# Attention probability-times-V path: the last diagonal block of each chunk moved to a plain fp32 product, with the supporting buffers, constants and counts reworked

A Trainium2 kernel in raw Bass, reviewed for correctness before it was run.

## The reference

~~~python
import numpy as np
import jax
import jax.numpy as jnp
def _softmax(x, axis=-1):
    return jax.nn.softmax(x, axis=axis)
def _gelu(x):
    return jax.nn.gelu(x, approximate=True)
def _silu(x):
    return jax.nn.silu(x)
def _sigmoid(x):
    return jax.nn.sigmoid(x)
def _layernorm(x, axis=-1, eps=1e-05):
    m = jnp.mean(x, axis=axis, keepdims=True)
    v = jnp.var(x, axis=axis, keepdims=True)
    return (x - m) / jnp.sqrt(v + eps)
def _scatter_add(tgt, idx, src, axis=0):
    return tgt.at[idx].add(src)
def _segment_sum(src, seg, n):
    return jax.ops.segment_sum(src, seg, n)
kernel_name = 'mk_seq_preln_d1_jaxref_r8_ea5418'
def setup_inputs(seed: int=0):
    np.random.seed(seed)
    _w = jnp.asarray
    def _L0_attn_setup():
        import jax, jax.numpy as jnp
        import numpy as np
        key = jax.random.key(seed)
        ks = jax.random.split(key, 5)
        B, S, D = (1, 512, 256)
        H, Dh = (16, 128)
        scale = 1.0 / np.sqrt(D).astype(np.float32)
        return {'x': jax.random.normal(ks[0], (B, S, D), dtype=jnp.float32), 'W_K': jax.random.normal(ks[1], (H, Dh, D), dtype=jnp.float32) * scale, 'W_Q': jax.random.normal(ks[2], (H, Dh, D), dtype=jnp.float32) * scale, 'W_V': jax.random.normal(ks[3], (H, Dh, D), dtype=jnp.float32) * scale, 'W_O': jax.random.normal(ks[4], (D, H * Dh), dtype=jnp.float32) * scale}
    _L0_attn_in = _L0_attn_setup()
    def _L0_ffn_setup():
        import jax, jax.numpy as jnp
        import numpy as np
        E = 32
        G = 8
        TOPK_GROUP = 4
        K = 8
        SCALE = 2.5
        H = 256
        I = 128
        SI = 256
        def _route(x, router_weight, bias):
            T = x.shape[0]
            logits = jnp.einsum('th,eh->te', x.astype(jnp.float32), router_weight.astype(jnp.float32))
            scores = jax.nn.sigmoid(logits)
            sc = scores + bias
            grp = sc.reshape(T, G, E // G)
            group_scores = jax.lax.top_k(grp, 2)[0].sum(-1)
            gidx = jax.lax.top_k(group_scores, TOPK_GROUP)[1]
            gmask = jnp.zeros((T, G), sc.dtype).at[jnp.arange(T)[:, None], gidx].set(1.0)
            smask = jnp.repeat(gmask, E // G, axis=1)
            sc_masked = jnp.where(smask > 0, sc, 0.0)
            topk_idx = jax.lax.top_k(sc_masked, K)[1]
            topk_w = jnp.take_along_axis(scores, topk_idx, axis=1)
            topk_w = topk_w / (topk_w.sum(-1, keepdims=True) + 1e-20)
            topk_w = topk_w * SCALE
            return (topk_idx, topk_w)
        key = jax.random.key(seed)
        ks = jax.random.split(key, 9)
        B, S = (2, 256)
        std = 0.02
        return {'hidden_states': jax.random.normal(ks[0], (B, S, H), jnp.float32), 'router_weight': jax.random.normal(ks[1], (E, H), jnp.float32) * std, 'e_score_correction_bias': jnp.zeros((E,), jnp.float32), 'gate_proj': jax.random.normal(ks[2], (E, I, H), jnp.float32) * std, 'up_proj': jax.random.normal(ks[3], (E, I, H), jnp.float32) * std, 'down_proj': jax.random.normal(ks[4], (E, H, I), jnp.float32) * std, 'shared_gate': jax.random.normal(ks[5], (SI, H), jnp.float32) * std, 'shared_up': jax.random.normal(ks[6], (SI, H), jnp.float32) * std, 'shared_down': jax.random.normal(ks[7], (H, SI), jnp.float32) * std}
    _L0_ffn_in = _L0_ffn_setup()
    _d = {'L0_attn_x': _L0_attn_in['x'], 'L0_attn_W_K': _L0_attn_in['W_K'], 'L0_attn_W_Q': _L0_attn_in['W_Q'], 'L0_attn_W_V': _L0_attn_in['W_V'], 'L0_attn_W_O': _L0_attn_in['W_O'], 'L0_ffn_router_weight': _L0_ffn_in['router_weight'], 'L0_ffn_e_score_correction_bias': _L0_ffn_in['e_score_correction_bias'], 'L0_ffn_gate_proj': _L0_ffn_in['gate_proj'], 'L0_ffn_up_proj': _L0_ffn_in['up_proj'], 'L0_ffn_down_proj': _L0_ffn_in['down_proj'], 'L0_ffn_shared_gate': _L0_ffn_in['shared_gate'], 'L0_ffn_shared_up': _L0_ffn_in['shared_up'], 'L0_ffn_shared_down': _L0_ffn_in['shared_down']}
    _x0 = _d['L0_attn_x']
    _d['L0_attn_x'] = jax.random.normal(jax.random.fold_in(jax.random.key(seed), 1), (2, 1024, 256), dtype=_x0.dtype)
    del _x0
    return _d
def reference(L0_attn_x, L0_attn_W_K, L0_attn_W_Q, L0_attn_W_V, L0_attn_W_O, L0_ffn_router_weight, L0_ffn_e_score_correction_bias, L0_ffn_gate_proj, L0_ffn_up_proj, L0_ffn_down_proj, L0_ffn_shared_gate, L0_ffn_shared_up, L0_ffn_shared_down):
    def _L0_attn_ref(x, W_K, W_Q, W_V, W_O):
        import jax, jax.numpy as jnp
        import numpy as np
        b, pos, d_model = x.shape
        d_head = W_K.shape[1]
        k = jnp.einsum('ihd,bpd->biph', W_K, x)
        q = jnp.einsum('ihd,bpd->biph', W_Q, x)
        v = jnp.einsum('ihd,bpd->biph', W_V, x)
        scores = jnp.einsum('biph,biqh->biqp', k, q)
        mask = jnp.tril(jnp.ones((pos, pos), dtype=x.dtype))
        masked = scores * mask - jnp.float32(10000000000.0) * (1.0 - mask)
        attn = jax.nn.softmax(masked / jnp.sqrt(jnp.float32(d_head)), axis=-1)
        z = jnp.einsum('biqp,biph->biqh', attn, v)
        z_flat = jnp.transpose(z, (0, 2, 1, 3)).reshape(b, pos, -1)
        out = jnp.einsum('df,bqf->bqd', W_O, z_flat)
        return out
    def _L0_ffn_ref(hidden_states, router_weight, e_score_correction_bias, gate_proj, up_proj, down_proj, shared_gate, shared_up, shared_down):
        import jax, jax.numpy as jnp
        import numpy as np
        E = 32
        G = 8
        TOPK_GROUP = 4
        K = 8
        SCALE = 2.5
        H = 256
        I = 128
        SI = 256
        def _route(x, router_weight, bias):
            T = x.shape[0]
            logits = jnp.einsum('th,eh->te', x.astype(jnp.float32), router_weight.astype(jnp.float32))
            scores = jax.nn.sigmoid(logits)
            sc = scores + bias
            grp = sc.reshape(T, G, E // G)
            group_scores = jax.lax.top_k(grp, 2)[0].sum(-1)
            gidx = jax.lax.top_k(group_scores, TOPK_GROUP)[1]
            gmask = jnp.zeros((T, G), sc.dtype).at[jnp.arange(T)[:, None], gidx].set(1.0)
            smask = jnp.repeat(gmask, E // G, axis=1)
            sc_masked = jnp.where(smask > 0, sc, 0.0)
            topk_idx = jax.lax.top_k(sc_masked, K)[1]
            topk_w = jnp.take_along_axis(scores, topk_idx, axis=1)
            topk_w = topk_w / (topk_w.sum(-1, keepdims=True) + 1e-20)
            topk_w = topk_w * SCALE
            return (topk_idx, topk_w)
        B, S, Hd = hidden_states.shape
        x = hidden_states.reshape(-1, Hd)
        T = x.shape[0]
        topk_idx, topk_w = _route(x, router_weight, e_score_correction_bias)
        topk_w = topk_w.astype(x.dtype)
        coeff = jnp.zeros((T, E), x.dtype).at[jnp.arange(T)[:, None], topk_idx].add(topk_w)
        def body(acc, ws):
            g, u, d, c = ws
            h = jax.nn.silu(x @ g.T) * (x @ u.T)
            return (acc + c[:, None] * (h @ d.T), None)
        out, _ = jax.lax.scan(body, jnp.zeros_like(x), (gate_proj, up_proj, down_proj, coeff.T))
        shared = jax.nn.silu(x @ shared_gate.T) * (x @ shared_up.T) @ shared_down.T
        return (out + shared).reshape(B, S, Hd)
    x = L0_attn_x
    x = x + _L0_attn_ref(_layernorm(x, axis=-1), L0_attn_W_K, L0_attn_W_Q, L0_attn_W_V, L0_attn_W_O)
    x = x + _L0_ffn_ref(_layernorm(x, axis=-1), L0_ffn_router_weight, L0_ffn_e_score_correction_bias, L0_ffn_gate_proj, L0_ffn_up_proj, L0_ffn_down_proj, L0_ffn_shared_gate, L0_ffn_shared_up, L0_ffn_shared_down)
    return x
_drawn_inputs = setup_inputs
def setup_inputs(seed=0):
    import zlib
    import numpy as np
    out = dict(_drawn_inputs(seed))
    spreads = {'L0_ffn_e_score_correction_bias': (0.0, 0.8)}
    factors = {'L0_ffn_router_weight': 8.0,
     'L0_ffn_gate_proj': 5.846,
     'L0_ffn_up_proj': 5.78,
     'L0_ffn_down_proj': 5.789,
     'L0_ffn_shared_gate': 3.684,
     'L0_ffn_shared_up': 3.647,
     'L0_ffn_shared_down': 3.64}
    for name, (base, spread) in spreads.items():
        noise = np.random.default_rng([zlib.crc32(name.encode()), seed]).standard_normal(out[name].shape)
        drawn = base * np.exp(spread * noise) if base else spread * noise
        out[name] = jnp.asarray(drawn.astype(out[name].dtype))
    for name, factor in factors.items():
        out[name] = (out[name] * factor).astype(out[name].dtype)
    return out
~~~

## The kernel before

This version passed the check below.

Parts that the change does not touch are left out, as marked.

~~~python
import concourse.bass as bass
import numpy as np
from concourse import mybir
from contextlib import ExitStack
F32 = mybir.dt.float32
F32R = mybir.dt.float32r
BF16 = mybir.dt.bfloat16
ALU = mybir.AluOpType
ACT = mybir.ActivationFunctionType
AX = mybir.AxisListType
P = 128
B, S, D = 2, 1024, 256
H, DH = 16, 128
E, I, SI = 32, 128, 256
G, TOPG, TOPK = 8, 4, 8
SCALE = 2.5
EPS = 1e-5
MASKED = -1.0e30
NEVER = -3.0e38
ND = D // P
NT = S // P
NQ = 512
NC = S // NQ
BC = NQ // P
PAIRS = H // 2
EX = E + SI // I
PAIR = """
# ... lines 28 to 32 left out
START = """
# ... lines 34 to 36 left out
MIDDLE = """
# ... lines 38 to 43 left out
ROUTE = """
# ... lines 45 to 50 left out
LAST = """
# ... lines 52 to 58 left out
PROJ = [(1, "q", 0), (1, "k", 0), (1, "q", 1), (1, "k", 1),
        (0, "q", 0), (0, "k", 0), (0, "q", 1), (0, "k", 1)] + [(None, "v", n) for n in range(NT // 2)]
NX = len(PROJ)
X_OWN = 4
ROWS = 2 * NT
TRS = 2 * (BC + NT)
BANKED = TRS + 2 * 2 * NC
NP = B * PAIRS
STATS, APPLY = 2 * BC + 1, BC + 4
TILES = 96
PT = TILES // 2
WORD = 16
BIG = 16384.0
GU = 2 * ND * I
RING, WC = 8, 2 * GU
PRE, WITH_PRE = 6, 5
PRE_LAST = EX - PRE * WITH_PRE
NEWTON = range(NC, B * NC + 2)
NS = B * NT
NTASK = NS + B * PT
LEAD, DEALT_BEHIND = 4, (26, 34, 42, 50)
NSH = SI // I
TAIL = 36
COMBINE = NT + PT + 6
LAST_ROUTED = NT + B * PT - 1
BY_DVE = 5
BY_PE = NT - BY_DVE
ADDS = NT * TOPK + BY_DVE * TOPK
YQ, XQ, GATHERS = 4, 4, 60
SCATTER_FROM, GATHER_FROM = 15, 15 + NT * TOPK // 2
# ... lines 89 to 97 left out
TASKS = dealt()
# ... lines 99 to 136 left out
START, PAIR, MIDDLE = items(START), items(PAIR), items(MIDDLE)
ROUTE, LAST = items(ROUTE), items(LAST) + after_attention()
SLOTS = woven(PAIR, [("G", 0, n) for n in range(10)] + [("K", 0, 0), ("Q", 0, 0)])
DISPATCH = woven(PAIR, [("K", 0, n) for n in range(1, 7)] + [("J", 0, 0), ("Z", 0, 0)]
                 + [("K", 0, n) for n in range(7, 19)])
def flat(t):
    return t[:, :, :].rearrange("p a b -> p (a b)")
def walk(order):
# ... lines 145 to 165 left out
RUNS = runs()
X_ROUTE, X_SLOTS, X_DISPATCH, X_LAST = RUNS[2][3], RUNS[3][3], RUNS[4][3], RUNS[-1][3]
# ... lines 168 to 193 left out
def build(nc, ctx, x, w_a, w_b, w_o, router, bias, experts, out):
    def sb(name, shape, dt=F32, until=ctx):
        return until.enter_context(nc.sbuf_tensor(name, shape, dt))
    def sem(name):
        return ctx.enter_context(nc.semaphore("s_" + name))
    ws = nc.dram_tensor("ws", [EX, P, 2 * GU], F32, kind="Internal").ap()
    xs = [nc.dram_tensor(f"xs_{b}", [TILES * P, D], F32, kind="Internal").ap() for b in range(B)]
# ... lines 201 to 217 left out
    score, biased = sb("score", [P, NT, E]), sb("biased", [P, NT, E])
    pair_a, pair_b, group = sb("pair_a", [P, NT, G]), sb("pair_b", [P, NT, G]), sb("group", [P, NT, G])
    rank, kept = sb("rank", [P, NT, G]), sb("kept", [P, NT, G])
    best, taken = sb("best", [P, NT, 8]), sb("taken", [P, NT, E])
    total, inv_total = sb("total", [P, NT]), sb("inv_total", [P, NT])
    coeff = sb("coeff", [P, NT, E])
    below, thr = sb("below", [P, E, E], BF16), sb("thr", [P, NT])
    tri, ones = sb("tri", [P, P], BF16), sb("ones", [P, P], BF16)
    chosen, seen = sb("chosen", [P, NT, E], BF16), sb("seen", [P, NT + 1, E], BF16)
    slots = [sb(f"slots{b}", [P, NT, TOPK], mybir.dt.int32) for b in range(B)]
    ck = [sb(f"ck{b}", [P, NT, TOPK]) for b in range(B)]
    tiles, base, end = sb("tiles", [P, E]), sb("base", [P, E]), sb("end", [P, E])
    number_int = sb("number_int", [1, TILES], mybir.dt.int32)[:, :]
    number, owner = sb("number", [1, TILES]), sb("owner", [1, TILES])
    need = [sb(f"need{b}", [1, TOPK], mybir.dt.int32) for b in range(B)]
    owners = [sb(f"owners{b}", [1, TILES // WORD], mybir.dt.int32) for b in range(B)]
    bit, gain = sb("bit", [1, TILES]), sb("gain", [1, TILES])
    bits = sb("bits", [1, TILES // WORD])
    ends = [sb(f"ends{b}", [1, E], mybir.dt.int32) for b in range(B)]
    expT_b1, counts_b1 = raw_a[0:E, :], raw_b[:, 0:(NT + 1) * E]
    with ExitStack() as attention:
        prob = [sb(f"prob{c}", [P, BC, NQ * (c + 1)], F32, attention) for c in range(NC)]
        pT_hi = [sb(f"pT_hi{n}", [P, NQ], F32R, attention) for n in range(3)]
        pT_lo = [sb(f"pT_lo{n}", [P, NQ], F32R, attention) for n in range(3)]
        split_to = [sb(f"split_to{n}", [P, 2 * GU + 2 * D], F32R, attention) for n in range(2)]
        raw = [sb(f"raw{n}", [P, GU + D], F32, attention) for n in range(2)]
        v_hi = [sb(f"v_hi{a}", [P, NT, DH], F32R, attention) for a in range(2)]
        v_lo = [sb(f"v_lo{a}", [P, NT, DH], F32R, attention) for a in range(2)]
        v_raw = sb("v_raw", [P, NT, DH], F32, attention)
        q_hi = [sb(f"q_hi{a}", [P, S], F32R, attention) for a in range(2)]
        q_lo = [sb(f"q_lo{a}", [P, S], F32R, attention) for a in range(2)]
        k_hi = [sb(f"k_hi{a}", [P, S], F32R, attention) for a in range(2)]
        k_lo = [sb(f"k_lo{a}", [P, S], F32R, attention) for a in range(2)]
        b_hi, b_lo = [sb(w, [P, 512], F32R, attention) for w in ("b_hi", "b_lo")]
        raw_o = sb("raw_o", [P, 2, D], F32, attention)
        o_hi = [sb(f"o_hi{a}", [P, D], F32R, attention) for a in range(2)]
        o_lo = [sb(f"o_lo{a}", [P, D], F32R, attention) for a in range(2)]
        pL_hi, pL_lo = [sb(w, [P, 2 * P], F32R, attention) for w in ("pL_hi", "pL_lo")]
        z_hi, z_lo = [sb(w, [P, NQ], F32R, attention) for w in ("z_hi", "z_lo")]
    with ExitStack() as routing:
        sb("below_split", [P, 6 * S + 6 * NQ], F32, routing)
        room_b0 = [sb(f"room{n}", [P, S], F32, routing) for n in range(3)]
        counts_b0 = sb("counts", [P, (NT + 1) * E], F32, routing)
        expT_b0 = sb("expT", [E, S], F32, routing)
    ring_cols = sb("ring", [P, RING * WC], F32R)
    above_ring = sb("above_ring", [P, 4 * D])
    shared_gu = [sb(f"shared_gu{n}", [P, 2 * GU], F32R)[:, :] for n in range(NSH)]
    shared_down = [sb(f"shared_down{n}", [P, D])[:, :] for n in range(NSH)]
    down_cols = sb("ring_down", [P, RING * D])
    ring_down = [down_cols[:, n * D:(n + 1) * D] for n in range(RING)]
# ... lines 268 to 290 left out
    ps_s = [ctx.enter_context(nc.psum_tensor(f"ps_s{n}", [P, S], F32)) for n in range(2)]
    ps_t = [ctx.enter_context(nc.psum_tensor(f"ps_t{n}", [P, NQ], F32)) for n in range(2)]
    ps_z = ctx.enter_context(nc.psum_tensor("ps_z", [P, NQ], F32))
    ps_x = ctx.enter_context(nc.psum_tensor("ps_x", [P, NQ], F32))
# ... lines 295 to 318 left out
    s_xq, s_xT, s_xs_hi, s_xs_lo = [sem(f"xq{n}") for n in range(XQ)], sem("xT"), sem("xs_hi"), sem("xs_lo")
    s_gu, s_silu, s_h = sem("gu"), sem("silu"), sem("h")
    s_hT, s_hT_out = sem("hT"), sem("hT_out")
    s_y, s_y_out, s_y_add = sem("y"), sem("y_out"), sem("y_add")
    s_y_shared, s_shared = sem("y_shared"), sem("shared")
    s_ys = [sem(f"ys{n}") for n in range(YQ)]
    s_yg, s_acc = [sem(f"yg{n}") for n in range(GATHERS)], sem("acc")
    s_diagonal, s_sum = sem("diagonal"), sem("sum")
    s_need = sem("need")
    s_out = [sem(f"out{b}") for b in range(B)]
    EXP0, BANK0, PV0, X0, O0 = 2, 2, 3, 1, 1
    WS0, YS0 = 16, 16
    CONSTS = 25 + WORD
    X_SCORES = [X0 + x_before + count_of(order, ("M", b, 0)) + 1
                for b, (order, x_before) in enumerate([(ROUTE, X_ROUTE), (LAST, X_LAST)])]
    X_RANKS = [X0 + x_before + count_of(order, ("Q", b, 0)) + 1
               for b, (order, x_before) in enumerate([(SLOTS, X_SLOTS), (LAST, X_LAST)])]
    X_NEED = [X0 + x_before + count_of(order, ("Z", b, 0)) + 1
              for b, (order, x_before) in enumerate([(DISPATCH, X_DISPATCH), (LAST, X_LAST)])]
    X_TOKENS = X0 + X_LAST + count_of(LAST, ("Y", 2 * NC - 1, ND - 1)) + 1
    def done(g):
        what, b, i = TASKS[g]
        return (s_y, 2 * (b * PT + i) + 2) if what == "m" else (s_y_shared, b * NT + i + 1)
    def y_done(b, t):
        return b * TILES + t
    block = ctx.enter_context(nc.Block())
    @block.sync
    def _(sp):
# ... lines 347 to 353 left out
        for n in range(2):
            sp.dma_start(raw[n][:, 0:GU], experts[n][:, 0:GU]).then_inc(s_raw[n], 16)
            sp.sem_inc(s_ws[n], WS0)
        sp.wait_ge(s_const, CONSTS)
        def store_split(e, p, k, last):
            sp.wait_ge(s_pre, p * PRE + k + 1)
            sp.dma_start(ws[e], split_to[k % 2][:, 0:2 * GU].bitcast(F32)).then_inc(s_ws[k % 2], 16)
            if not last:
                sp.dma_start(raw[k % 2][:, 0:GU], experts[e + 2][:, 0:GU]).then_inc(s_raw[k % 2], 16)
        def pair(p, now, then, count, fill):
            sp.wait_ge(s_a, 2 * (p + 1))
            if then is not None:
# ... lines 366 to 403 left out
        for n in range(NSH):
            sp.dma_start(shared_gu[n].bitcast(F32), ws[E + n]).then_inc(s_shared, 16)
            sp.dma_start(shared_down[n], experts[E + n][:, GU:]).then_inc(s_shared, 16)
        sp.wait_ge(s_pv, PV0 + NP * TRS)
        for e in range(E):
            if e >= RING:
# ... lines 410 to 433 left out
    def _(pool):
# ... lines 435 to 446 left out
        for signal in s_ys:
            pool.sem_inc(signal, YS0)
        def split(hi, lo, src, count, done):
            pool.tensor_tensor(hi, src, zero[:, 0:1].to_broadcast([P, src.shape[-1]]),
                               ALU.add).then_inc(s_pool, 1)
            pool.wait_ge(s_pool, count + 1)
            pool.tensor_tensor(lo, src, hi.bitcast(F32), ALU.subtract).then_inc(done, 1)
        def power(q):
            pool.wait_ge(s_stats, (q + 1) * STATS)
# ... lines 456 to 460 left out
            pool.wait_ge(s_apply, apply_count(q - 1))
            pool.wait_ge(s_pow, own + 1)
            pool.tensor_tensor(tmp[:, k, :], inv[:, k, :], inv[:, k, :], ALU.mult).then_inc(s_pow, 1)
            pool.wait_ge(s_pow, own + 2)
            pool.tensor_tensor(tmp2[:, k, :], tmp[:, k, :], var[:, k, :], ALU.mult).then_inc(s_pow, 1)
            pool.wait_ge(s_pow, own + 3)
            pool.tensor_scalar(tmp[:, k, :], tmp2[:, k, :], -0.5, 1.5, ALU.mult, ALU.add).then_inc(s_pow, 1)
            pool.wait_ge(s_pow, own + 4)
            pool.tensor_tensor(scale[:, k, :], inv[:, k, :], tmp[:, k, :], ALU.mult).then_inc(s_pow, 1)
        def split_a(count):
            for part in range(2):
                at = slice(part * 512, (part + 1) * 512)
                split(a_hi[:, at], a_lo[:, at], raw_a[:, at], count + part, s_a)
        power(0)
        power(1)
        pool.wait_ge(s_apply, APPLY - BC)
        pool.wait_ge(s_raw_a, 16)
        split_a(0)
        pool.wait_ge(s_raw_b, 16)
        split(b_hi[:, :], b_lo[:, :], raw_b[:, :], 2, s_b)
        pool.wait_ge(s_raw_o[0], 16)
        split(o_hi[0][:, :], o_lo[0][:, :], raw_o[:, 0, :], 3, s_o[0])
        pool.wait_ge(s_in, 32)
        split(flat(rw_hi), flat(rw_lo), flat(rw), 4, s_router)
        pool.memset(pL_hi[:, 0:P].bitcast(F32), 0.0).then_inc(s_const, 1)
        pool.memset(pL_lo[:, 0:P].bitcast(F32), 0.0).then_inc(s_const, 1)
        pool.memset(flat(taken), 0.0).then_inc(s_const, 1)
        pool.memset(ones[:, :], 1.0).then_inc(s_const, 1)
        pool.memset(seen[:, 0, :], 0.0).then_inc(s_const, 1)
        pool.memset(tri[:, :], 1.0).then_inc(s_const, 1)
        pool.memset(below[:, :, :], 1.0).then_inc(s_const, 1)
        pool.memset(earlier[:, :, :], 1.0).then_inc(s_const, 1)
        pool.memset(gain[:, :], 0.0).then_inc(s_const, 1)
        for i in range(WORD):
            pool.memset(bit[:, :].rearrange("p (w i) -> p w i", i=WORD)[:, :, i],
                        float(2 ** (4 + i)) if i else 0.0).then_inc(s_const, 1)
        pool.iota(number_int, pattern=[[1, TILES]], base=0, channel_multiplier=0).then_inc(s_const, 1)
        pool.iota(thr_int, pattern=[[P, NT]], base=0, channel_multiplier=0).then_inc(s_const, 1)
        pool.wait_ge(s_const, 18 + 1 + WORD)
        pool.tensor_copy(number[:, :], number_int).then_inc(s_const, 1)
        pool.tensor_copy(thr[:, 1:], thr_int[:, 1:]).then_inc(s_const, 1)
        pool.memset(thr[:, 0:1], -1.0).then_inc(s_const, 1)
        pool.affine_select(out=tri[:, :], in_=tri[:, :], compare_op=ALU.is_gt, fill=0.0,
                           base=0, pattern=[[1, P]], channel_multiplier=-1).then_inc(s_const, 1)
        pool.affine_select(out=below[:, :, :], in_=below[:, :, :], compare_op=ALU.is_gt, fill=0.0,
                           base=0, pattern=[[1, E], [-1, E]], channel_multiplier=0).then_inc(s_const, 1)
        pool.affine_select(out=earlier[:, :, :], in_=earlier[:, :, :], compare_op=ALU.is_gt, fill=0.0,
                           base=0, pattern=[[1, G], [-1, G]], channel_multiplier=0).then_inc(s_const, 1)
        def split_v1(p, count, x_before):
            pool.wait_ge(s_x_free, x_before + X0)
            pool.wait_ge(s_pv, PV0 + p * TRS)
            split(flat(v_hi[1]), flat(v_lo[1]), flat(v_raw), count, s_v1)
        def split_o1(p, count):
            pool.wait_ge(s_raw_o[1], 16 * p + 16)
            pool.wait_ge(s_bank, p * BANKED + 1)
            split(o_hi[1][:, :], o_lo[1][:, :], raw_o[:, 1, :], count, s_o[1])
        def pre_split(p, k, count):
            pool.wait_ge(s_raw[k % 2], 16 * (PRE // 2 * p + k // 2) + 16)
            pool.wait_ge(s_ws[k % 2], 16 * (PRE // 2 * p + k // 2) + WS0)
            split(split_to[k % 2][:, 0:GU], split_to[k % 2][:, GU:2 * GU], raw[k % 2][:, 0:GU], count, s_pre)
        def scatter(b, i):
            t, k = divmod(i, TOPK)
            pool.indirect_dma_start(
                xs[b], bass.IndirectOffsetOnAxis(ap=slots[b][:, t, k:k + 1], axis=0),
                xn[:, t, :], None).then_inc(s_xs[b], 16)
        def paced_scatters(p, values, done):
            for n, v in enumerate(values):
                pool.wait_ge(s_pv, PV0 + p * TRS + v)
                scatter(0, (p - PAIRS - 3) * 16 + done + n)
        def pair(b, p, order, x_before):
            early = b == 0
            looped = not isinstance(p, int)
            own = PRE if looped and early else PRE_LAST * (not looped and p == WITH_PRE)
            n = (6 + PRE) * p + 5 if own else 6 * p + 5 + EX
            if order is not LAST:
                pool.wait_ge(s_raw_a, 16 * p + 32)
                pool.wait_ge(s_x, x_before)
                split_a(n)
                n += 2
                if order is MIDDLE:
                    power(2)
                    power(3)
                elif order is ROUTE:
                    power(4)
                    power(5)
                if own:
                    pre_split(p, 0, n)
                    n += 1
            split_v1(p, n, x_before)
            split_o1(p, n + 1)
            n += 2
            for k in range(1, min(own, 3)):
                pre_split(p, k, n)
                n += 1
            if order is LAST:
                return
            dispatching = not early and p >= PAIRS + 3
            if dispatching:
                if p == PAIRS + 3:
                    pool.wait_ge(s_slots, 1)
                    pool.wait_ge(s_zeroed, 16 * B * PAIRS)
                paced_scatters(p, range(1, 4), 0)
            pool.wait_ge(s_raw_b, 16 * p + 32)
# ... lines 564 to 567 left out
            pool.wait_ge(s_raw_o[0], 16 * p + 32)
            pool.wait_ge(s_pv, PV0 + p * TRS + t_count(2, 0) + 1)
            split(o_hi[0][:, :], o_lo[0][:, :], raw_o[:, 0, :], n + 1, s_o[0])
            n += 2
# ... lines 572 to 608 left out
    def _(pe):
        pe.sem_inc(s_pv, PV0)
        pe.wait_ge(s_const, 8)
        def three(to, w_hi, w_lo, m_hi, m_lo, start, stop, joins=False):
            pe.matmul(to, w_hi, m_hi, start=start, stop=False, skip_group_check=joins)
            pe.matmul(to, w_hi, m_lo, start=False, stop=False, skip_group_check=joins)
# ... lines 615 to 655 left out
                last = three(to[:, k0:k1], q_hi[a][:, q], q_lo[a][:, q], k_hi[a][:, k0:k1],
                             k_lo[a][:, k0:k1], not diagonal, True, diagonal)
            last.then_inc(s_scores, 1)
        def transpose(c, n, bank, use, rows):
            pe.wait_ge(s_bank_free, use + BANK0 - 1)
            pe.wait_ge(s_exp, rows + EXP0)
            for j in range(max(n - c * BC, 0), BC):
                last = pe.transpose(bank[:, j * P:(j + 1) * P], prob[c][:, j, n * P:(n + 1) * P],
                                    ident[:, :])
            last.then_inc(s_bank, 1)
        def times_v(a, c, n, t, t_use):
            pe.wait_ge(s_bank_free, t_use + BANK0 + 1)
            diag = max(n - c * BC, 0)
            if diag == BC - 1:
                m_hi, m_lo, q0 = pL_hi[:, :], pL_lo[:, :], (BC - 2) * P
            else:
                q0 = diag * P
                m_hi, m_lo = pT_hi[t % 3][:, q0:], pT_lo[t % 3][:, q0:]
            three(ps_z[:, q0:], v_hi[a][:, n, :], v_lo[a][:, n, :], m_hi, m_lo, n == 0,
                  n == (c + 1) * BC - 1).then_inc(s_pv, 1)
        def project_out(a, n, bank, use, chunk, weights):
            pe.wait_ge(s_bank_free, use + BANK0 - 1)
            pe.wait_ge(s_z_lo, chunk)
            pe.wait_ge(s_o[a], weights)
            for j in range(2):
                q = slice((2 * n + j) * P, (2 * n + j + 1) * P)
                last = three(bank[:, j * D:(j + 1) * D], z_hi[:, q], z_lo[:, q],
                             o_hi[a][:, :], o_lo[a][:, :], True, True)
            last.then_inc(s_bank, 1)
        def attend(kind, k, n, m, p, order, x_before):
            a, c = k // 2, k % 2
            if kind == "R":
# ... lines 688 to 694 left out
            elif kind == "V":
                if a == 1 and n == 0:
                    pe.wait_ge(s_v1, p + 1)
                times_v(a, c, n, m, p * BANKED + count_of(order, ("T", k, n)))
            elif kind == "W":
                project_out(a, n, ps_t[m % 2], p * BANKED + m, p * 4 + k + 1,
                            p + 1 if a == 0 else p + 1 + O0)
        def logits(b, c, to):
            at = slice(b * S + c * NQ, b * S + (c + 1) * NQ)
            for d in range(ND):
                last = three(to[0:E, :], rw_hi[:, d, :], rw_lo[:, d, :], xT_hi[:, d, at],
                             xT_lo[:, d, at], d == 0, d == ND - 1)
            last.then_inc(s_x, 1)
        def transpose_scores(to, b):
            for t in range(NT):
                last = pe.transpose(to[:, t * E:(t + 1) * E], expT[b][:, t * P:(t + 1) * P],
                                    ident[0:E, 0:E])
            last.then_inc(s_x, 1)
        def count_ranks(b):
# ... lines 714 to 717 left out
            pe.matmul(ps_x[:, NT * E:(NT + 1) * E], ones[:, :], seen[:, NT, :],
                      start=True, stop=True).then_inc(s_x, 1)
        def turn(to, t, rows):
            pe.transpose(to, t, ident[0:rows, 0:rows]).then_inc(s_x, 1)
        weights, downs, at_tile = {}, {}, {}
        def expert(b, j):
# ... lines 724 to 773 left out
        def transpose_h(g):
            if g == 0:
                pe.wait_ge(s_bank_free, BANK0 + NP * BANKED)
            else:
                pe.wait_ge(s_hT_out, g)
# ... lines 779 to 782 left out
        def down(g):
# ... lines 784 to 786 left out
            if g == 0:
                pe.wait_ge(s_bank_free, BANK0 + NP * BANKED)
            elif g == 1:
                pe.wait_ge(s_z_lo, NP * 4)
# ... lines 791 to 813 left out
        for kind, k, n, m in walk(START):
# ... lines 815 to 823 left out
            elif kind == "R":
                scores(0, n, n, count_of(START, ("X", X_OWN + 1, 0)) + 1)
        pe.wait_ge(s_const, CONSTS)
        pe.wait_ge(s_router, 1)
        def pair(b, p, order, x_before):
# ... lines 829 to 868 left out
    def _(act):
# ... lines 870 to 872 left out
        act.sem_inc(s_exp, EXP0)
        def xn_high(half, d, bank, use):
            act.wait_ge(s_x, use + 1)
            act.activation(xT_hi[:, d, half * NQ:(half + 1) * NQ], bank[:, :],
                           ACT.Copy).then_inc(s_x_hi, 1)
        def project(n, bank, use):
            a, what, part = PROJ[n]
            act.wait_ge(s_x, use + 1)
            if what == "v":
                src = bank[:, :].rearrange("p (t a h) -> p a t h", t=2, a=2)
                t = slice(2 * part, 2 * part + 2)
                act.activation(v_raw[:, t, :], src[:, 1], ACT.Copy)
                act.activation(v_hi[0][:, t, :], src[:, 0], ACT.Copy).then_inc(s_x_hi, 1)
            elif what == "q":
                act.activation(q_hi[a][:, part * NQ:(part + 1) * NQ], bank[:, :], ACT.Copy,
                               scale=DH ** -0.5).then_inc(s_x_hi, 1)
            else:
                act.activation(k_hi[a][:, part * NQ:(part + 1) * NQ], bank[:, :],
                               ACT.Copy).then_inc(s_x_hi, 1)
        def exponentials(r, row):
            act.wait_ge(s_max, row + 1)
            c, j = r // BC, r % BC
            act.activation(prob[c][:, j, 0:width(r)], ps_s[r % 2][:, 0:width(r)], ACT.Exp,
                           bias=neg_max[:, r:r + 1],
                           accum_out=row_sum[:, c, j:j + 1]).then_inc(s_exp, 1)
        def attend(kind, k, n, m, p):
            c = k % 2
            if kind == "R":
                na, c_, is_next = scored(k)
                r = c_ * BC + n
                exponentials(r, (p + 1) * ROWS + r if is_next else p * ROWS + na * NT + r)
            elif kind == "T":
                t = t_count(k, n)
                act.wait_ge(s_bank, p * BANKED + m + 1)
                act.wait_ge(s_pv, p * TRS + t + PV0 - 2)
                j = max(n - c * BC, 0)
                to = pL_hi[:, P:] if j == BC - 1 else pT_hi[t % 3][:, j * P:]
                act.activation(to, ps_t[m % 2][:, j * P:], ACT.Copy).then_inc(s_hi, 1)
            elif kind == "V" and n == (c + 1) * BC - 1:
                act.wait_ge(s_pv, p * TRS + m + PV0 + 1)
                act.activation(z_hi[:, :], ps_z[:, :], ACT.Copy).then_inc(s_z_hi, 1)
        def load_rows(q):
            b, i = divmod(q, PT // 2)
            if i == 0:
                act.wait_ge(s_xs[b], 16 * NT * TOPK)
            act.dma_start(xq[q % XQ], xs[b][i * NQ:(i + 1) * NQ, :].rearrange("(t p) d -> p t d", p=P))\
                .then_inc(s_xq[q % XQ], 16)
        def rows_due(u):
            q = u // 2 + XQ
# ... lines 922 to 929 left out
        def moe(kind, g):
# ... lines 931 to 940 left out
            elif kind == "B":
                act.wait_ge(s_hT, g + 1)
                if g >= 2:
                    act.wait_ge(*done(g - 2))
                act.activation(hT[g % 2], ps_hT, ACT.Copy).then_inc(s_hT_out, 1)
                if g >= 2 and g - 2 != LAST_ROUTED and is_rows(g - 2) and TASKS[g - 2][2] % 2:
                    store_rows((TASKS[g - 2][1] * PT + TASKS[g - 2][2]) // 2)
            elif kind == "C" and what == "m":
# ... lines 949 to 952 left out
                act.activation(yq[q % YQ][:, u % 2 * NQ:(u % 2 + 1) * NQ], ps_y[g % 2],
                               ACT.Copy).then_inc(s_y_out, 1)
                if g == LAST_ROUTED:
                    store_rows(u // 2)
            elif kind == "E":
                act.wait_ge(s_xT, u + 1)
                act.wait_ge(s_gu, 1 if u < 2 else routed_at(u - 2) + 1)
                act.activation(xs_hi[u % 2], ps_xT[u % 2], ACT.Copy).then_inc(s_xs_hi, 1)
                for q in rows_due(u):
                    load_rows(q)
# ... lines 963 to 970 left out
        def pair(_, p, order, x_before):
            for kind, k, n, m in walk(order):
# ... lines 973 to 980 left out
                elif kind == "M":
                    act.wait_ge(s_x, x_before + m + 1)
                    act.activation(flat(score), ps_x[:, 0:NT * E], ACT.Copy).then_inc(s_x_hi, 1)
                elif kind == "Q":
                    act.wait_ge(s_x, x_before + m + 1)
                    act.activation(counts[k], ps_x[:, 0:(NT + 1) * E], ACT.Copy).then_inc(s_x_hi, 1)
                elif kind == "J":
                    act.wait_ge(s_x, x_before + m + 1)
                    act.activation(worst_by[k], ps_x[0:NT * TOPK, 0:P], ACT.Copy).then_inc(s_x_hi, 1)
                elif kind == "Z":
                    act.wait_ge(s_x, x_before + m + 1)
                    act.activation(worst_row[k], ps_x[0:1, 0:NT * TOPK], ACT.Copy).then_inc(s_x_hi, 1)
                elif kind in "ABCE":
                    moe(kind, k)
# ... lines 995 to 1007 left out
    def _(dve):
        dve.sem_inc(s_bank_free, BANK0)
        dve.sem_inc(s_x_free, X0)
        def norm(q, stage):
# ... lines 1012 to 1014 left out
            if stage < 2:
# ... lines 1016 to 1018 left out
                if stage == 1:
                    dve.wait_ge(s_stats, own + BC)
                    for t in range(BC):
                        dve.bn_aggr(mv[:, k, t, :], stats[:, k, t, :]).then_inc(s_stats, 1)
                    dve.wait_ge(s_stats, own + 2 * BC)
                    dve.tensor_scalar(var[:, k, :], mv[:, k, :, 1], EPS, None,
                                      ALU.add).then_inc(s_stats, 1)
                return
            if stage == 2:
                own = apply_count(q)
                dve.wait_ge(s_pow, pow_count(q + 1))
                if q not in NEWTON:
                    dve.tensor_tensor(tmp[:, k, :], inv[:, k, :], inv[:, k, :],
                                      ALU.mult).then_inc(s_apply, 1)
                    dve.wait_ge(s_apply, own + 1)
                    dve.tensor_tensor(tmp2[:, k, :], tmp[:, k, :], var[:, k, :],
                                      ALU.mult).then_inc(s_apply, 1)
                    dve.wait_ge(s_apply, own + 2)
                    dve.tensor_scalar(tmp[:, k, :], tmp2[:, k, :], -0.5, 1.5, ALU.mult, ALU.add)\
                        .then_inc(s_apply, 1)
                    dve.wait_ge(s_apply, own + 3)
                    dve.tensor_tensor(scale[:, k, :], inv[:, k, :], tmp[:, k, :],
                                      ALU.mult).then_inc(s_apply, 1)
                    dve.wait_ge(s_apply, own + 4)
            for t in range(2 * stage - 4, 2 * stage - 2):
                dve.tensor_scalar(xn[:, q % NC * BC + t, :], acc[:, tile + t, :], mv[:, k, t, 0:1],
                                  scale[:, k, t:t + 1], ALU.subtract, ALU.mult).then_inc(s_apply, 1)
        def xn_low(half, d, bank, use):
            at = slice(half * NQ, (half + 1) * NQ)
            dve.wait_ge(s_x_hi, use + 1)
            dve.tensor_tensor(xT_lo[:, d, at], bank[:, :], xT_hi[:, d, at].bitcast(F32),
                              ALU.subtract).then_inc(s_x_free, 1)
        def project(n, bank, use):
            a, what, part = PROJ[n]
            dve.wait_ge(s_x_hi, use + 1)
            if what == "v":
                src = bank[:, :].rearrange("p (t a h) -> p a t h", t=2, a=2)
                t = slice(2 * part, 2 * part + 2)
                dve.tensor_tensor(v_lo[0][:, t, :], src[:, 0], v_hi[0][:, t, :].bitcast(F32),
                                  ALU.subtract).then_inc(s_x_free, 1)
            elif what == "q":
                at = slice(part * NQ, (part + 1) * NQ)
                dve.scalar_tensor_tensor(q_lo[a][:, at], bank[:, :], DH ** -0.5,
                                         q_hi[a][:, at].bitcast(F32), ALU.mult,
                                         ALU.subtract).then_inc(s_x_free, 1)
            else:
                at = slice(part * NQ, (part + 1) * NQ)
                dve.tensor_tensor(k_lo[a][:, at], bank[:, :], k_hi[a][:, at].bitcast(F32),
                                  ALU.subtract).then_inc(s_x_free, 1)
        def maximum(r, row):
            dve.wait_ge(s_scores, row + 1)
            dve.tensor_reduce(neg_max[:, r:r + 1], ps_s[r % 2][:, 0:width(r)], AX.X, ALU.max,
                              negate=True).then_inc(s_max, 1)
        def attend(kind, k, n, m, b, p):
            a, c = k // 2, k % 2
            if kind == "R":
                na, c_, is_next = scored(k)
                r = c_ * BC + n
                maximum(r, (p + 1) * ROWS + r if is_next else p * ROWS + na * NT + r)
            elif kind == "T":
                t = t_count(k, n)
                j = max(n - c * BC, 0)
                hi = pL_hi[:, P:] if j == BC - 1 else pT_hi[t % 3][:, j * P:]
                lo = pL_lo[:, P:] if j == BC - 1 else pT_lo[t % 3][:, j * P:]
                dve.wait_ge(s_hi, p * TRS + t + 1)
                dve.tensor_tensor(lo, ps_t[m % 2][:, j * P:], hi.bitcast(F32),
                                  ALU.subtract).then_inc(s_bank_free, 1)
                if n == 0:
                    dve.reciprocal(inv_sum[:, c, :], row_sum[:, c, :]).then_inc(s_inv, 1)
            elif kind == "V" and n == (c + 1) * BC - 1:
                dve.wait_ge(s_z_hi, p * 4 + k + 1)
                dve.tensor_tensor(z_lo[:, :], ps_z[:, :], z_hi[:, :].bitcast(F32),
                                  ALU.subtract).then_inc(s_z_lo, 1)
            elif kind == "W":
                dve.wait_ge(s_bank, p * BANKED + m + 1)
                dve.wait_ge(s_inv, p * 4 + k + 1)
                for j in range(2):
                    q = 2 * n + j
                    to = acc[:, b * NT + c * BC + q, :]
                    last = dve.scalar_tensor_tensor(
                        to, ps_t[m % 2][:, j * D:(j + 1) * D], inv_sum[:, c, q:q + 1],
                        to, ALU.mult, ALU.add)
                last.then_inc(s_bank_free, 1)
        routed = 0
        def step(*instructions):
# ... lines 1104 to 1110 left out
        def route(b, stage):
# ... lines 1112 to 1129 left out
            elif stage == 3:
                if b == 0:
                    for n in range(2):
                        dve.wait_ge(s_ws[n], 16 * (EX // 2) + WS0)
                    dve.wait_ge(s_zeroed, 16 * B * PAIRS)
                above, level = rank_parts[b]
# ... lines 1136 to 1247 left out
        written = {}
        def last_write(b, t, signal, count):
            if (b, t) in written:
                dve.wait_ge(*written[b, t])
            written[b, t] = signal, count
        def moe(kind, g):
# ... lines 1254 to 1263 left out
            elif kind == "C" and what == "s":
                if g == 0:
                    dve.wait_ge(s_bank_free, BANK0 + NP * BANKED)
                dve.wait_ge(*done(g))
                last_write(b, i, s_y_add, b * NT + i + 1)
                to = acc[:, b * NT + i, :]
                dve.tensor_tensor(to, ps_y[g % 2][:, 0:D], to, ALU.add).then_inc(s_y_add, 1)
            elif kind == "E":
                dve.wait_ge(s_xs_hi, u + 1)
                dve.tensor_tensor(xs_lo[u % 2], ps_xT[u % 2], xs_hi[u % 2].bitcast(F32),
                                  ALU.subtract).then_inc(s_xs_lo, 1)
        def combine(b, i):
            t, k = gathered(i)
# ... lines 1277 to 1292 left out
        dve.wait_ge(s_in, 32)
        dve.wait_ge(s_const, CONSTS)
        def pair(b, p, order, x_before):
            for kind, k, n, m in walk(order):
                if kind == "N":
                    if n == 0 and order is LAST and k >= NC:
                        use = count_of(order, ("W", k, 1)) + 1
                        dve.wait_ge(s_bank_free, BANK0 + p * BANKED + use)
                    if n == 2 and order is LAST and k == NC:
                        dve.wait_ge(s_xs[0], 16 * NT * TOPK)
# ... lines 1303 to 1307 left out
                elif kind == "L":
                    dve.wait_ge(s_x_hi, x_before + m + 1)
                    part = expT[k][:, n * NQ:(n + 1) * NQ]
                    dve.tensor_scalar(part, part, 1.0, None, ALU.add).then_inc(s_x_free, 1)
                elif kind == "M":
                    dve.wait_ge(s_x_hi, x_before + m + 1)
                    dve.reciprocal(flat(score), flat(score)).then_inc(s_x_free, 1)
                elif kind == "G":
                    route(k, n)
# ... lines 1317 to 1349 left out
def kernel(**inputs):
# ... lines 1351 to 1380 left out
    args = [nc.dram_tensor(k, v.shape, mybir.dt.from_np(v.dtype), kind="ExternalInput").ap()
            for k, v in arrays.items()]
    out = nc.dram_tensor("out_dram", (B, S, D), F32, kind="ExternalOutput").ap()
# ... lines 1384 to 1387 left out
~~~

## The change

The last diagonal 128-column block of each attention chunk was padded with a zero half and run as three split fp32r matmuls. The change computes it as one fp32 matmul of an unsplit copy of the V tile (`v_last`) with an unsplit transposed probability block (`pL`). That drops the zero padding, two memsets and the vector engine's subtraction for that block. To make room in SBUF, `number_int` becomes a view of `score`, which is not needed until routing.

~~~diff
--- before.py
+++ after.py
@@ -226,9 +226,9 @@
     chosen, seen = sb("chosen", [P, NT, E], BF16), sb("seen", [P, NT + 1, E], BF16)
     slots = [sb(f"slots{b}", [P, NT, TOPK], mybir.dt.int32) for b in range(B)]
     ck = [sb(f"ck{b}", [P, NT, TOPK]) for b in range(B)]
     tiles, base, end = sb("tiles", [P, E]), sb("base", [P, E]), sb("end", [P, E])
-    number_int = sb("number_int", [1, TILES], mybir.dt.int32)[:, :]
+    number_int = flat(score)[0:1, 0:TILES].bitcast(mybir.dt.int32)
     number, owner = sb("number", [1, TILES]), sb("owner", [1, TILES])
     need = [sb(f"need{b}", [1, TOPK], mybir.dt.int32) for b in range(B)]
     owners = [sb(f"owners{b}", [1, TILES // WORD], mybir.dt.int32) for b in range(B)]
     bit, gain = sb("bit", [1, TILES]), sb("gain", [1, TILES])
@@ -251,9 +251,10 @@
         b_hi, b_lo = [sb(w, [P, 512], F32R, attention) for w in ("b_hi", "b_lo")]
         raw_o = sb("raw_o", [P, 2, D], F32, attention)
         o_hi = [sb(f"o_hi{a}", [P, D], F32R, attention) for a in range(2)]
         o_lo = [sb(f"o_lo{a}", [P, D], F32R, attention) for a in range(2)]
-        pL_hi, pL_lo = [sb(w, [P, 2 * P], F32R, attention) for w in ("pL_hi", "pL_lo")]
+        pL = sb("pL", [P, P], F32, attention)
+        v_last = [sb(f"v_last{a}", [P, NC, DH], F32, attention) for a in range(2)]
         z_hi, z_lo = [sb(w, [P, NQ], F32R, attention) for w in ("z_hi", "z_lo")]
     with ExitStack() as routing:
         sb("below_split", [P, 6 * S + 6 * NQ], F32, routing)
         room_b0 = [sb(f"room{n}", [P, S], F32, routing) for n in range(3)]
@@ -327,9 +328,9 @@
     s_need = sem("need")
     s_out = [sem(f"out{b}") for b in range(B)]
     EXP0, BANK0, PV0, X0, O0 = 2, 2, 3, 1, 1
     WS0, YS0 = 16, 16
-    CONSTS = 25 + WORD
+    CONSTS = 23 + WORD
     X_SCORES = [X0 + x_before + count_of(order, ("M", b, 0)) + 1
                 for b, (order, x_before) in enumerate([(ROUTE, X_ROUTE), (LAST, X_LAST)])]
     X_RANKS = [X0 + x_before + count_of(order, ("Q", b, 0)) + 1
                for b, (order, x_before) in enumerate([(SLOTS, X_SLOTS), (LAST, X_LAST)])]
@@ -481,10 +482,8 @@
         pool.wait_ge(s_raw_o[0], 16)
         split(o_hi[0][:, :], o_lo[0][:, :], raw_o[:, 0, :], 3, s_o[0])
         pool.wait_ge(s_in, 32)
         split(flat(rw_hi), flat(rw_lo), flat(rw), 4, s_router)
-        pool.memset(pL_hi[:, 0:P].bitcast(F32), 0.0).then_inc(s_const, 1)
-        pool.memset(pL_lo[:, 0:P].bitcast(F32), 0.0).then_inc(s_const, 1)
         pool.memset(flat(taken), 0.0).then_inc(s_const, 1)
         pool.memset(ones[:, :], 1.0).then_inc(s_const, 1)
         pool.memset(seen[:, 0, :], 0.0).then_inc(s_const, 1)
         pool.memset(tri[:, :], 1.0).then_inc(s_const, 1)
@@ -495,9 +494,9 @@
             pool.memset(bit[:, :].rearrange("p (w i) -> p w i", i=WORD)[:, :, i],
                         float(2 ** (4 + i)) if i else 0.0).then_inc(s_const, 1)
         pool.iota(number_int, pattern=[[1, TILES]], base=0, channel_multiplier=0).then_inc(s_const, 1)
         pool.iota(thr_int, pattern=[[P, NT]], base=0, channel_multiplier=0).then_inc(s_const, 1)
-        pool.wait_ge(s_const, 18 + 1 + WORD)
+        pool.wait_ge(s_const, 16 + 1 + WORD)
         pool.tensor_copy(number[:, :], number_int).then_inc(s_const, 1)
         pool.tensor_copy(thr[:, 1:], thr_int[:, 1:]).then_inc(s_const, 1)
         pool.memset(thr[:, 0:1], -1.0).then_inc(s_const, 1)
         pool.affine_select(out=tri[:, :], in_=tri[:, :], compare_op=ALU.is_gt, fill=0.0,
@@ -508,9 +507,10 @@
                            base=0, pattern=[[1, G], [-1, G]], channel_multiplier=0).then_inc(s_const, 1)
         def split_v1(p, count, x_before):
             pool.wait_ge(s_x_free, x_before + X0)
             pool.wait_ge(s_pv, PV0 + p * TRS)
-            split(flat(v_hi[1]), flat(v_lo[1]), flat(v_raw), count, s_v1)
+            pool.tensor_copy(v_last[1][:, :, :], v_raw[:, BC - 1::BC, :]).then_inc(s_pool, 1)
+            split(flat(v_hi[1]), flat(v_lo[1]), flat(v_raw), count + 1, s_v1)
         def split_o1(p, count):
             pool.wait_ge(s_raw_o[1], 16 * p + 16)
             pool.wait_ge(s_bank, p * BANKED + 1)
             split(o_hi[1][:, :], o_lo[1][:, :], raw_o[:, 1, :], count, s_o[1])
@@ -530,9 +530,9 @@
         def pair(b, p, order, x_before):
             early = b == 0
             looped = not isinstance(p, int)
             own = PRE if looped and early else PRE_LAST * (not looped and p == WITH_PRE)
-            n = (6 + PRE) * p + 5 if own else 6 * p + 5 + EX
+            n = (7 + PRE) * p + 5 if own else 7 * p + 5 + EX
             if order is not LAST:
                 pool.wait_ge(s_raw_a, 16 * p + 32)
                 pool.wait_ge(s_x, x_before)
                 split_a(n)
@@ -546,10 +546,10 @@
                 if own:
                     pre_split(p, 0, n)
                     n += 1
             split_v1(p, n, x_before)
-            split_o1(p, n + 1)
-            n += 2
+            split_o1(p, n + 2)
+            n += 3
             for k in range(1, min(own, 3)):
                 pre_split(p, k, n)
                 n += 1
             if order is LAST:
@@ -664,16 +664,15 @@
                                     ident[:, :])
             last.then_inc(s_bank, 1)
         def times_v(a, c, n, t, t_use):
             pe.wait_ge(s_bank_free, t_use + BANK0 + 1)
-            diag = max(n - c * BC, 0)
-            if diag == BC - 1:
-                m_hi, m_lo, q0 = pL_hi[:, :], pL_lo[:, :], (BC - 2) * P
-            else:
-                q0 = diag * P
-                m_hi, m_lo = pT_hi[t % 3][:, q0:], pT_lo[t % 3][:, q0:]
+            q0 = max(n - c * BC, 0) * P
+            if n == (c + 1) * BC - 1:
+                pe.matmul(ps_z[:, q0:], v_last[a][:, c, :], pL[:, :], start=False, stop=True).then_inc(s_pv, 1)
+                return
+            m_hi, m_lo = pT_hi[t % 3][:, q0:], pT_lo[t % 3][:, q0:]
             three(ps_z[:, q0:], v_hi[a][:, n, :], v_lo[a][:, n, :], m_hi, m_lo, n == 0,
-                  n == (c + 1) * BC - 1).then_inc(s_pv, 1)
+                  False).then_inc(s_pv, 1)
         def project_out(a, n, bank, use, chunk, weights):
             pe.wait_ge(s_bank_free, use + BANK0 - 1)
             pe.wait_ge(s_z_lo, chunk)
             pe.wait_ge(s_o[a], weights)
@@ -881,8 +880,10 @@
             if what == "v":
                 src = bank[:, :].rearrange("p (t a h) -> p a t h", t=2, a=2)
                 t = slice(2 * part, 2 * part + 2)
                 act.activation(v_raw[:, t, :], src[:, 1], ACT.Copy)
+                if part % 2:
+                    act.activation(v_last[0][:, part // 2, :], src[:, 0, 1], ACT.Copy)
                 act.activation(v_hi[0][:, t, :], src[:, 0], ACT.Copy).then_inc(s_x_hi, 1)
             elif what == "q":
                 act.activation(q_hi[a][:, part * NQ:(part + 1) * NQ], bank[:, :], ACT.Copy,
                                scale=DH ** -0.5).then_inc(s_x_hi, 1)
@@ -905,9 +906,9 @@
                 t = t_count(k, n)
                 act.wait_ge(s_bank, p * BANKED + m + 1)
                 act.wait_ge(s_pv, p * TRS + t + PV0 - 2)
                 j = max(n - c * BC, 0)
-                to = pL_hi[:, P:] if j == BC - 1 else pT_hi[t % 3][:, j * P:]
+                to = pL[:, :] if j == BC - 1 else pT_hi[t % 3][:, j * P:]
                 act.activation(to, ps_t[m % 2][:, j * P:], ACT.Copy).then_inc(s_hi, 1)
             elif kind == "V" and n == (c + 1) * BC - 1:
                 act.wait_ge(s_pv, p * TRS + m + PV0 + 1)
                 act.activation(z_hi[:, :], ps_z[:, :], ACT.Copy).then_inc(s_z_hi, 1)
@@ -1077,13 +1078,15 @@
                 maximum(r, (p + 1) * ROWS + r if is_next else p * ROWS + na * NT + r)
             elif kind == "T":
                 t = t_count(k, n)
                 j = max(n - c * BC, 0)
-                hi = pL_hi[:, P:] if j == BC - 1 else pT_hi[t % 3][:, j * P:]
-                lo = pL_lo[:, P:] if j == BC - 1 else pT_lo[t % 3][:, j * P:]
                 dve.wait_ge(s_hi, p * TRS + t + 1)
-                dve.tensor_tensor(lo, ps_t[m % 2][:, j * P:], hi.bitcast(F32),
-                                  ALU.subtract).then_inc(s_bank_free, 1)
+                if j == BC - 1:
+                    dve.sem_inc(s_bank_free, 1)
+                else:
+                    dve.tensor_tensor(pT_lo[t % 3][:, j * P:], ps_t[m % 2][:, j * P:],
+                                      pT_hi[t % 3][:, j * P:].bitcast(F32),
+                                      ALU.subtract).then_inc(s_bank_free, 1)
                 if n == 0:
                     dve.reciprocal(inv_sum[:, c, :], row_sum[:, c, :]).then_inc(s_inv, 1)
             elif kind == "V" and n == (c + 1) * BC - 1:
                 dve.wait_ge(s_z_hi, p * 4 + k + 1)
~~~

## The check

The check is the build for the chip, then a run in the instruction-level simulator with its race detector on. The run must end, and the outputs must be finite and agree with the reference within bounds. The ways it can end:

A. it passes
B. a data race: two accesses to the same memory (SBUF, PSUM or DRAM) that nothing orders, a PSUM bank conflict among them
C. a semaphore race: a wait that different increments can meet, or an increment or clear that is not ordered with a wait and can change what the wait sees
D. deadlock or hang: instructions wait on each other for ever, whether the build finds the cycle, the simulator stops, or the run times out
E. NaN or inf turns up in an output or on the way
F. wrong values: finite, but they differ from the reference by more than the check allows
G. a read of memory that was never written or still holds another tile's data, or an access out of bounds
H. the build refuses the kernel: no space, an operand or instruction that the hardware rules do not allow, or a check of the builder such as low-precision accumulation
I. the chip stops the program with an error

## The review, before the run

**Constants.** `pe.wait_ge(s_const, 8)` and the old total imply eight increments before the memset list. What remains is 7 memsets, 16 `bit` memsets and 2 iotas, so 8 + 7 + 16 + 2 = 33 = `16 + 1 + WORD`. Six more give 39 = `23 + WORD`. Both match.

**`number_int` inside `score`.** It takes 96 of 256 columns. Pool writes it and copies it out after the s_const wait. ACT first writes `score` at item M, after a PE matmul issued behind `pe.wait_ge(s_const, CONSTS)`. Safe.

**`s_pool`.** A pair now makes 7 increments plus its pre-splits. `split_v1` uses n and n+1 and `split_o1` uses n+2, then `n += 3`. The bases `(7 + PRE) * p + 5` and `7 * p + 5 + EX` agree, including p = 5, where 13·5 + 5 = 70. The wait for `count + 2` puts the `v_last[1]` copy before `s_v1`.

**`v_last` contents.** `v_raw[:, BC - 1::BC, :]` picks tiles 3 and 7. For head 0, parts 1 and 3 with t = 1 also give 3 and 7. ACT writes `v_last[0]` just before the counted `v_hi[0]` copy, the same pattern as `v_raw`. Its last reads come no later than the old reads of `v_hi[0]`.

**`pL` reuse.** Its uses are tiles 3, 11, 15, 23 and then 27, at least four apart. ACT's `s_pv` wait guarantees tile t−3 has finished. Safe.

**PSUM group and numerics.** Shapes are [128,128] by [128,128] into `ps_z[:, 384:]`. The chunk's first matmul starts the bank, and the fp32 product accumulates with `start=False`. Precision does not fall.

**Space.** Attention grows by 128 columns (512 B) and the persistent part shrinks by 384 B, a net 128 B per partition. Part of the layout is not shown, so a small risk remains.

**Least trusted: the new `dve.sem_inc(s_bank_free, 1)`.** For j == BC−1 the subtraction that used to carry this increment is gone. A bare increment after `dve.wait_ge(s_hi, ...)` replaces it.

Where no `W` use comes between, the preceding increment on the same semaphore belongs to the `pT_lo` subtraction of tile t−1 and fires when that engine instruction completes. The bare increment is executed by the sequencer. The Trainium skill, "PSUM — Partial Sum Buffer", says the sequencer waits only for earlier instructions to be dispatched, so a trailing increment is no completion signal.

The `s_hi` wait does not close the gap. `s_hi` for tile t comes from ACT, which waits for the PE transpose of t and for `s_pv` through t−3. That transpose waits for `use + BANK0 - 1`, meaning bank use−2 is free. Nothing in this chain requires DVE to have finished t−1. Triple-buffered `pT` and double-buffered `ps_t` suggest that T(t) runs ahead of V(t−1).

Take chunk 0 with tiles 0..3 on bank uses 0..3. V(2) waits for `s_bank_free >= 2 + BANK0 + 1 = 5`. The intended fifth count is the tile 2 subtraction. With 2 + 2 = 4 already present, the bare increment of tile 3 also makes 5. PE could then read `pT_lo[2]` while DVE still writes it.

A transpose on use 4 also waits for 5. It could overwrite `ps_t[0]` while the tile 2 subtraction still reads it.

The timing is plausible. The tile 2 subtraction covers 256 columns, while ACT's `pL` copy covers 128 and can run beside it.

A score row between T(2) and T(3) would restore order through `s_max` and ACT. There are only 16 rows for 24 transposes per pair, and LAST has no following pair to score, so this cannot hold everywhere unless the hidden order arranges it. Earlier `sem_inc` calls in view only seed semaphores at start-up, so they do not vouch for this use.

The first symptom should be the ambiguous wait. The unordered `pT_lo` or `ps_t` access follows from it. If the race detector takes bare increments as ordered in engine order, the version passes.

A 0.27, B 0.11, C 0.49, D 0.01, E 0.01, F 0.03, G 0.02, H 0.05, I 0.01

Forecast: C

## The result

The version failed with a semaphore race.

~~~text
SemaphoreRace: PE (I-3925) waits for semaphore $129 s_bank_free >= 15, which can be met by DVE (I-21209) (incremented it to 15) and also by DVE (I-21213) (incremented it to 16): on hardware the wait may pass after either.
~~~

## The repair

A later version passed the same check. Against the failing version:

~~~diff
--- before.py
+++ after.py
@@ -246,19 +246,19 @@
         v_raw = sb("v_raw", [P, NT, DH], F32, attention)
         q_hi = [sb(f"q_hi{a}", [P, S], F32R, attention) for a in range(2)]
         q_lo = [sb(f"q_lo{a}", [P, S], F32R, attention) for a in range(2)]
         k_hi = [sb(f"k_hi{a}", [P, S], F32R, attention) for a in range(2)]
         k_lo = [sb(f"k_lo{a}", [P, S], F32R, attention) for a in range(2)]
         b_hi, b_lo = [sb(w, [P, 512], F32R, attention) for w in ("b_hi", "b_lo")]
         raw_o = sb("raw_o", [P, 2, D], F32, attention)
         o_hi = [sb(f"o_hi{a}", [P, D], F32R, attention) for a in range(2)]
         o_lo = [sb(f"o_lo{a}", [P, D], F32R, attention) for a in range(2)]
-        pL = sb("pL", [P, P], F32, attention)
+        pL, turn_mark = sb("pL", [P, P], F32, attention), sb("turn_mark", [P, 1], F32, attention)
         v_last = [sb(f"v_last{a}", [P, NC, DH], F32, attention) for a in range(2)]
         z_hi, z_lo = [sb(w, [P, NQ], F32R, attention) for w in ("z_hi", "z_lo")]
     with ExitStack() as routing:
         sb("below_split", [P, 6 * S + 6 * NQ], F32, routing)
         room_b0 = [sb(f"room{n}", [P, S], F32, routing) for n in range(3)]
         counts_b0 = sb("counts", [P, (NT + 1) * E], F32, routing)
         expT_b0 = sb("expT", [E, S], F32, routing)
     ring_cols = sb("ring", [P, RING * WC], F32R)
     above_ring = sb("above_ring", [P, 4 * D])
@@ -502,19 +502,20 @@
         pool.affine_select(out=tri[:, :], in_=tri[:, :], compare_op=ALU.is_gt, fill=0.0,
                            base=0, pattern=[[1, P]], channel_multiplier=-1).then_inc(s_const, 1)
         pool.affine_select(out=below[:, :, :], in_=below[:, :, :], compare_op=ALU.is_gt, fill=0.0,
                            base=0, pattern=[[1, E], [-1, E]], channel_multiplier=0).then_inc(s_const, 1)
         pool.affine_select(out=earlier[:, :, :], in_=earlier[:, :, :], compare_op=ALU.is_gt, fill=0.0,
                            base=0, pattern=[[1, G], [-1, G]], channel_multiplier=0).then_inc(s_const, 1)
         def split_v1(p, count, x_before):
             pool.wait_ge(s_x_free, x_before + X0)
             pool.wait_ge(s_pv, PV0 + p * TRS)
-            pool.tensor_copy(v_last[1][:, :, :], v_raw[:, BC - 1::BC, :]).then_inc(s_pool, 1)
+            pool.tensor_tensor(v_last[1][:, :, :], v_raw[:, BC - 1::BC, :],
+                               zero[:, 0:1].unsqueeze(2).to_broadcast([P, NC, DH]), ALU.add).then_inc(s_pool, 1)
             split(flat(v_hi[1]), flat(v_lo[1]), flat(v_raw), count + 1, s_v1)
         def split_o1(p, count):
             pool.wait_ge(s_raw_o[1], 16 * p + 16)
             pool.wait_ge(s_bank, p * BANKED + 1)
             split(o_hi[1][:, :], o_lo[1][:, :], raw_o[:, 1, :], count, s_o[1])
         def pre_split(p, k, count):
             pool.wait_ge(s_raw[k % 2], 16 * (PRE // 2 * p + k // 2) + 16)
             pool.wait_ge(s_ws[k % 2], 16 * (PRE // 2 * p + k // 2) + WS0)
             split(split_to[k % 2][:, 0:GU], split_to[k % 2][:, GU:2 * GU], raw[k % 2][:, 0:GU], count, s_pre)
@@ -1075,19 +1076,19 @@
             if kind == "R":
                 na, c_, is_next = scored(k)
                 r = c_ * BC + n
                 maximum(r, (p + 1) * ROWS + r if is_next else p * ROWS + na * NT + r)
             elif kind == "T":
                 t = t_count(k, n)
                 j = max(n - c * BC, 0)
                 dve.wait_ge(s_hi, p * TRS + t + 1)
                 if j == BC - 1:
-                    dve.sem_inc(s_bank_free, 1)
+                    dve.tensor_copy(turn_mark[:, :], pL[:, 0:1]).then_inc(s_bank_free, 1)
                 else:
                     dve.tensor_tensor(pT_lo[t % 3][:, j * P:], ps_t[m % 2][:, j * P:],
                                       pT_hi[t % 3][:, j * P:].bitcast(F32),
                                       ALU.subtract).then_inc(s_bank_free, 1)
                 if n == 0:
                     dve.reciprocal(inv_sum[:, c, :], row_sum[:, c, :]).then_inc(s_inv, 1)
             elif kind == "V" and n == (c + 1) * BC - 1:
                 dve.wait_ge(s_z_hi, p * 4 + k + 1)
                 dve.tensor_tensor(z_lo[:, :], ps_z[:, :], z_hi[:, :].bitcast(F32),
~~~

## Which parts matter

Each of these was run through the same check:

- only the part of the repair at lines 255 to 255 (from `pL = sb("pL", [P, P], F32, attention)`) of the failing version: failed with a semaphore race, as before
- only the part of the repair at lines 511 to 511 (from `pool.tensor_copy(v_last[1][:, :, :], v_raw[:, BC - 1::BC, :]).then_inc`) of the failing version: failed with a semaphore race, as before
- the repair without its part at lines 511 to 511 (from `pool.tensor_copy(v_last[1][:, :, :], v_raw[:, BC - 1::BC, :]).then_inc`) of the failing version: passed the check
- the repair without its part at lines 1084 to 1084 (from `dve.sem_inc(s_bank_free, 1)`) of the failing version: failed with a semaphore race, as before

## Why

**The fault.** For the last diagonal tile of a chunk, the change removed the vector subtraction and kept only its count:

`dve.wait_ge(s_hi, p * TRS + t + 1)`
`if j == BC - 1: dve.sem_inc(s_bank_free, 1)`

Every other increment of `s_bank_free` in the code shown, after the start-up seed, rides on a vector-engine instruction through `.then_inc`. This one stands alone. The Trainium skill, "PSUM — Partial Sum Buffer", classes semaphore operations as sequencer-only: they wait for earlier instructions to be dispatched, not completed. So the bare increment may land before the increment of the preceding subtraction.

**The arithmetic.** `s_bank_free` starts at `BANK0` = 2, so 15 is the thirteenth later increment and 16 the fourteenth. Pair 0 has four tiles for k = 0, two `W` uses and eight tiles for k = 1. The item order is left out above. If both `W` uses of k = 0 come before tile 6 of k = 1, that tile's subtraction makes 15. Tile 7, the bare increment, makes 16. That fits the message.

Under that order, tile 6 is bank use 12 and tile 7 is use 13.
- Tile 7's transpose waits for `use + BANK0 - 1` = 14, which needs only uses 0 to 11.
- ACT's copy for tile 7 waits for `p * TRS + t + PV0 - 2`. With t = 11 that is 12, or nine finished V products, tiles 0 to 8 in `t` numbering. Tile 6 is t = 10.
- Neither wait requires the subtraction of use 12 to be complete, so through these two waits `s_hi` for tile 7 does not imply it.

A wait for 15 means exactly that subtraction. In the code shown, two kinds of PE wait have this value. `times_v` of tile 6 waits for 12 + `BANK0` + 1. The writer of use 14, on the same `ps_t` bank as use 12, waits for 14 + `BANK0` - 1. The bare increment can supply the fifteenth count instead, which is the ambiguity reported.

**The repair.** The part that matters is

`dve.tensor_copy(turn_mark[:, :], pL[:, 0:1]).then_inc(s_bank_free, 1)`

The count now belongs to an instruction in the vector engine's FIFO queue, behind the earlier subtraction, and fires when that copy completes. The copied value is not used in the code shown; the copy exists to carry the increment. This restores the ordering by which the earlier, passing version counted `s_bank_free`, so it cures the race and does more than silence the report. The copy's read of `pL` is also ordered. It follows `s_hi`, and the V product of that tile waits for the copy's count before ACT can later overwrite `pL`.

The runs agree. The repair without this part failed with a semaphore race. The declaration of `turn_mark` at line 255 failed alone and only provides the copy's destination. Line 511, which turns the Pool `tensor_copy` into an addition of zero, has nothing to do with the fault: alone it failed, and the repair without it passed.

**Not settled.** The message does not say which kind of PE wait I-3925 is, and the item order that fixes the tile numbers is left out above. Why the first report comes at 15, and not at the matching place in the k = 0 chunk, is not shown. A score row between two tiles there would order them through `s_max` and ACT.

## On a chip

It could do harm: by the Trainium skill, "PSUM — Partial Sum Buffer", a sequencer-only increment can fire while earlier engine work is in flight. PE could then read `pT_lo` before DVE has finished writing it, or write a `ps_t` bank that DVE is still reading, which that page gives as a `PSUM_COLLISION`. How often the window would open is not shown, and no chip run was made.

## The review in hindsight

The review was right in letter and in line. The deciding step was to treat `dve.sem_inc(s_bank_free, 1)` as a sequencer instruction and then ask whether `dve.wait_ge(s_hi, ...)` closed the gap. It traced `s_hi` back through ACT, the transpose and `s_pv`, and concluded that "Nothing in this chain requires DVE to have finished t−1." The part runs agree on the line: every run that kept it failed with the race, and the repair without line 511, which replaces it, passed.

Its worked example, tile 2 of chunk 0 with a wait for 5, is not the place reported, which has 15 and 16. The review had allowed for this by noting that a score row between two tiles would restore order through `s_max`. Running the same arithmetic on the last two tiles of the second chunk of pair 0 gives 15 and 16, if the two `W` uses come first.

Its side checks on the constants, the `s_pool` counts and the reuse of `pL` and `score` are consistent with the run that changed only lines 255 and 1084 and passed.

## What to carry to other kernels

When a change removes an engine instruction that carried a semaphore count, check what now carries that count. A bare increment on the same queue is no substitute if a waiter takes the count to mean that earlier work on that engine is complete. Trace the wait in front of the bare increment and see whether it implies that the previous increment has happened. If it does not, carry the count on an instruction that the same engine executes behind that work, as the repair did with a one-column copy, and check that this instruction's own reads and writes are ordered.
